# A change to a kernel

A Trainium2 kernel in Tile for eight cores. Each change is traced through the code before it is run; then its result is given, and at the end why.

## The inputs

From the reference program:

~~~python
kernel_name = 'mk_conv_attn_hybrid_d2_conv_nchw512_r2_86bd14'
~~~

The reference program's inputs, by name, type and shape, before any split over the cores:

~~~text
x: bfloat16 [4, 256, 32, 32]
L0_conv_norm_gamma: bfloat16 [256]
L0_conv_norm_beta: bfloat16 [256]
L0_conv_wq: bfloat16 [256, 256]
L0_conv_bq: bfloat16 [256]
L0_conv_wk: bfloat16 [256, 256]
L0_conv_bk: bfloat16 [256]
L0_conv_wv: bfloat16 [256, 256]
L0_conv_bv: bfloat16 [256]
L0_conv_wp: bfloat16 [256, 256]
L0_conv_bp: bfloat16 [256]
L1_attn_q_w: bfloat16 [256, 256]
L1_attn_k_w: bfloat16 [256, 256]
L1_attn_v_w: bfloat16 [256, 256]
L1_attn_o_w: bfloat16 [256, 256]
L1_attn_gate_w: bfloat16 [512, 256]
L1_attn_up_w: bfloat16 [512, 256]
L1_attn_down_w: bfloat16 [256, 512]
L1_attn_norm1_w: bfloat16 [256]
L1_attn_norm2_w: bfloat16 [256]
L1_ffn_gate_w: bfloat16 [8, 256]
L1_ffn_w1: bfloat16 [8, 1024, 256]
L1_ffn_b1: bfloat16 [8, 1024]
L1_ffn_w2: bfloat16 [8, 256, 1024]
L1_ffn_b2: bfloat16 [8, 256]
~~~

## The kernel

This version passes the check below. Parts that the changes do not touch are left out, as marked.

~~~python
import numpy as np
import concourse.bass as bass
import concourse.tile as tile
from concourse import mybir
from concourse.libnrt import (
    TRN2_NUM_CORES_PER_NODE as NODE,
    PhysicalAddress,
    get_dma_mask_from_physical,
    logical_to_physical_core_id,
)
F32 = mybir.dt.float32
F16 = mybir.dt.float16
BF16 = mybir.dt.bfloat16
I32 = mybir.dt.int32
NTL = 15
U32 = mybir.dt.uint32
ALU = mybir.AluOpType
ACTF = mybir.ActivationFunctionType
AX = mybir.AxisListType
P = 128
MX = 1.0 - 1e-5
EPS32 = 1.1920928955078125e-07
def input_shard_spec():
    return {
        "x": (("core_a", "core_b"), None, None, None),
        "L1_ffn_w1": (("core_a", "core_b", "hbm"), None, None),
        "L1_ffn_w2": (("core_a", "core_b", "hbm"), None, None),
    }
def kernel(tc, ins, outs):
    nc = tc.nc
    out = outs[0]
    groups = [list(range(8))]
# ... lines 33 to 44 left out
    with ExitStack() as st:
# ... lines 46 to 50 left out
        KEEP = {"vis", "ident_f", "ident", "identb", "ones", "one8", "tri", "iota8", "iotaj", "iotas", "thr", "tokid",
                "mhalf", "xm", "i8f", "wk_", "r4", "r4i", "b1T", "w_b2", "wmgT", "t1", "mv1", "every"}
        def T(shape, dt=F32, name=None, tag=None, bufs=None):
            kw = {}
            if bufs is not None:
                kw["bufs"] = bufs
            return (sb if name in KEEP else pool["cur"]).tile(shape, dt, name=name, tag=tag or name, **kw)
        def PA(shape, dt=F32, name="pa"):
            return ps.tile(shape, dt, name=name, tag="pa", bufs=2)
        def PB(shape, dt=F32, name="pb"):
            return ps.tile(shape, dt, name=name, tag="pb", bufs=3)
        def PW(shape, dt=F32, name="pw"):
            return ps.tile(shape, dt, name=name, tag="pw", bufs=1)
        def p2p(arm):
            first = arm.logical - arm.logical % 8
            me = arm.pa.phys
            def send(cl, dst, src, sem, to):
                there = logical_to_physical_core_id(first + to, arm.node_id_4, trn_type="TRN2")
                pa = PhysicalAddress.from_phys(there, node_id=arm.node_id_4)
                mask = get_dma_mask_from_physical(me, there)
                cl.remote_dma(dst, src, remote_sem=sem, pid=pa.pnc, routing_id=pa.rid, dma_engine_mask=mask)
                return bin(mask).count("1")
            return arm.logical % 8, send
        pid = nc.partition_id()
        c_idx = pid % 2
        nc_idx = 1 - c_idx
        nc.scalar.preload_act_table_set("natural_log_exp_and_others")
        xsb = T([P, 2, 1024], BF16, "xsb", tag="g1")
        xin = ins["x"][0].rearrange("(cc p) h w -> p cc (h w)", p=P)
        for cc in range(2):
            nc.sync.dma_start(out=xsb[:, cc], in_=xin[:, cc])
        def load_col(name, eng):
            t = T([P, 2], BF16, "c_" + name)
            with nc.allow_non_contiguous_dma(reason="tiny"):
                eng.dma_start(out=t[:], in_=ins[name].rearrange("(r p) -> p r", p=P), allow_slow_non_contiguous=True)
            return t
        def load_row(name):
            t = T([1, 256], BF16, "r_" + name)
            nc.gpsimd.dma_start(out=t[:], in_=ins[name].rearrange("(a b) -> a b", a=1))
            return t
        def load_w(name, rows, cols, eng, src=None, tag=None):
            t = T([P, rows // P, cols], BF16, "w_" + name, tag=tag)
            s = ins[name] if src is None else src
            eng.dma_start(out=t[:], in_=s.rearrange("(r p) c -> p r c", p=P))
            return t
# ... lines 96 to 100 left out
        beta = load_col("L0_conv_norm_beta", nc.scalar)
        wp0 = load_w("L0_conv_wp", 256, 256, nc.sync)
        wv0 = load_w("L0_conv_wv", 256, 256, nc.sync)
        wq0 = load_w("L0_conv_wq", 256, 256, nc.sync)
        wk0 = load_w("L0_conv_wk", 256, 256, nc.sync)
        bq = load_col("L0_conv_bq", nc.sync)
        bv = load_col("L0_conv_bv", nc.sync)
        w1_own = load_w("L1_ffn_w1", 1024, 256, nc.sync, ins["L1_ffn_w1"][0], tag="g7")
        w2_own = load_w("L1_ffn_w2", 256, 1024, nc.sync, ins["L1_ffn_w2"][0])
        mhalf = T([P, 16], F32, "mhalf")
        nc.gpsimd.memset(mhalf[:], -0.5)
        bp_row = load_row("L0_conv_bp")
        vis = T([P, 4], F32, "vis")
        nc.gpsimd.dma_start(out=vis[:], in_=vis_d[bass.ds(c_idx, 1)].squeeze(0))
        n1_row = load_row("L1_attn_norm1_w")
        n2_row = load_row("L1_attn_norm2_w")
        wqa = load_w("L1_attn_q_w", 256, 256, nc.sync)
        wka = load_w("L1_attn_k_w", 256, 256, nc.sync)
        wva = load_w("L1_attn_v_w", 256, 256, nc.sync)
        woa = load_w("L1_attn_o_w", 256, 256, nc.sync)
        wga = load_w("L1_attn_gate_w", 512, 256, nc.sync)
        wua = load_w("L1_attn_up_w", 512, 256, nc.sync)
        wda = load_w("L1_attn_down_w", 256, 512, nc.sync)
        wmg = T([8, 256], BF16, "wmg")
        nc.sync.dma_start(out=wmg[:], in_=ins["L1_ffn_gate_w"][:, :])
        b1_nat = T([64, 128], BF16, "b1_nat")
        nc.sync.dma_start(out=b1_nat[:], in_=ins["L1_ffn_b1"].rearrange("e (t h) -> (e t) h", h=P))
        b2_sb = T([8, 256], BF16, "w_b2")
        nc.sync.dma_start(out=b2_sb[:], in_=ins["L1_ffn_b2"][:, :])
        stats = T([P, 2, 2, 6], F32, "stats")
        mv = T([P, 2, 2], F32, "mv")
# ... lines 132 to 137 left out
        nc.vector.tensor_add(mv[:, :, 1], mv[:, :, 1], msq[:])
        pg = PB([P, 2, 2])
        nc.tensor.matmul(pg[:], grp[:], mv[:], start=True, stop=True)
        gst = T([P, 2, 2], F32, "gst")
        nc.vector.tensor_copy(gst[:], pg[:])
        gvar = T([P, 2], F32, "gvar")
        nc.vector.tensor_mul(gvar[:], gst[:, :, 0], gst[:, :, 0])
        nc.vector.tensor_sub(gvar[:], gst[:, :, 1], gvar[:])
        nc.vector.tensor_scalar(gvar[:], gvar[:], 0.0, 1e-6, ALU.max, ALU.add)
        grstd = T([P, 2], F32, "grstd")
        nc.scalar.activation(grstd[:], gvar[:], ACTF.Ln)
        nc.scalar.activation(grstd[:], grstd[:], ACTF.Exp, scale=-0.5)
        ga = T([P, 2], F32, "ga")
        nc.vector.tensor_mul(ga[:], grstd[:], gamma[:])
        gb = T([P, 2], F32, "gb")
        nc.vector.tensor_mul(gb[:], gst[:, :, 0], ga[:])
        nc.vector.tensor_sub(gb[:], beta[:], gb[:])
        hn = T([P, 2, 1024], F16, "hn", tag="g2")
        for cc in range(2):
            nc.vector.tensor_scalar(hn[:, cc], xsb[:, cc], ga[:, cc:cc + 1], gb[:, cc:cc + 1], ALU.mult, ALU.add)
        xo = T([P, 2, 4, P], BF16, "xo")
        hno = T([P, 2, 4, P], F16, "hno")
        for src, dst, eng in ((xsb, xo, nc.gpsimd), (hn, hno, nc.vector)):
# ... lines 161 to 166 left out
        ident = T([P, P], F16, "ident")
# ... lines 168 to 178 left out
        trim = T([P, P], F16, "trim")
# ... lines 180 to 190 left out
        evac_flip = [0]
        def evac(dst, src):
            evac_flip[0] ^= 1
            if evac_flip[0]:
                nc.vector.tensor_copy(dst, src)
            else:
                nc.scalar.copy(dst, src)
        def transpose_w(src, R, C, dst, alloc=None):
            per = max(1, 8 // R)
            for c0 in range(0, C, per):
                n = min(per, C - c0)
                pt = (alloc or PW)([P, n, R * P], BF16, "ptw")
                for i in range(n):
                    for r in range(R):
                        nc.tensor.transpose(pt[:, i, r * P:(r + 1) * P], src[:, r, (c0 + i) * P:(c0 + i + 1) * P], identb[:])
                evac(dst[:, c0:c0 + n], pt[:])
        wpT = T([P, 2, 256], F16, "wpT")
        transpose_w(wp0, 2, 2, wpT, PB)
        WT = T([P, 2, 256], F16, "WT")
# ... lines 210 to 214 left out
        AT = T([P, 2, 256], F16, "AT")
# ... lines 216 to 261 left out
        mvt = T([P, 4, 2], F32, "mvt")
        h = T([P, 4, 256], F16, "h")
        hT = T([P, 2, 512], F16, "hT", tag="chan", bufs=2)
        X3 = T([P, 3, 4], F32, "X3")
        qkraw = T([P, 4, 512], F16, "qkraw")
        vraw = T([P, 4, 256], F32, "vraw")
        ss = T([P, 4, 2], F32, "ss")
        sums = T([P, 4, 8], F32, "sums")
        def conv_slot(s):
            pS = PA([P, 1024])
            for hf in range(2):
                for ck in range(2):
                    nc.tensor.matmul(pS[:, hf * 512:(hf + 1) * 512], qp[:, ck, s * P:(s + 1) * P], hn[:, ck, hf * 512:(hf + 1) * 512], start=(ck == 0), stop=(ck == 1))
            nm = T([P, 1], F32, "nm", bufs=2)
            nc.vector.tensor_reduce(nm[:], pS[:], AX.X, ALU.max, negate=True)
            pe_ = T([P, 1024], F16, "pexp", bufs=2)
            den = T([P, 1], F32, "den", bufs=2)
            nc.scalar.activation(pe_[:], pS[:], ACTF.Exp, bias=nm[:], accum_out=den[:])
            pT = PB([P, 8, P], F16, "pT")
            for j in range(8):
                nc.tensor.transpose(pT[:, j], pe_[:, j * P:(j + 1) * P], ident[:])
            pTs = T([P, 8, P], F16, "pTs", bufs=2)
            nc.vector.tensor_copy(pTs[:], pT[:])
            pO = PB([P, 256])
            for j in range(8):
                nc.tensor.matmul(pO[:], pTs[:, j], vp[:, j], start=(j == 0), stop=(j == 7))
            rden = T([P, 1], F32, "rden", bufs=2)
            nc.vector.reciprocal(rden[:], den[:])
            nc.vector.scalar_tensor_tensor(t0[:, s], pO[:], rden[:], xT[:, s], ALU.mult, ALU.add)
            st6 = T([P, 6], F32, "st6", bufs=2)
            nc.vector.bn_stats(st6[:], t0[:, s])
            nc.vector.bn_aggr(mvt[:, s], st6[:])
            nc.vector.scalar_tensor_tensor(h[:, s], t0[:, s], mvt[:, s, 0:1], w1b[:], ALU.subtract, ALU.mult)
        def qkv_slot(s):
            pt = PB([P, 2, P], F16, "phT")
            for d in range(2):
                nc.tensor.transpose(pt[:, d], h[:, s, d * P:(d + 1) * P], ident[:])
            nc.scalar.copy(hT[:, :, s * P:(s + 1) * P], pt[:])
            jk = T([P, 512], F32, "junk", bufs=3)
            nc.scalar.activation(jk[:, 256:512], h[:, s], ACTF.Square, accum_out=X3[:, 2, s:s + 1])
            pqk = PB([P, 512])
            for d in range(2):
                nc.tensor.matmul(pqk[:], hT[:, d, s * P:(s + 1) * P], wTqkv[:, d, 0:512], start=(d == 0), stop=(d == 1))
            pvv = PB([P, 256])
            for d in range(2):
                nc.tensor.matmul(pvv[:], hT[:, d, s * P:(s + 1) * P], wTqkv[:, d, 512:768], start=(d == 0), stop=(d == 1))
            nc.vector.tensor_copy(qkraw[:, s], pqk[:])
            nc.scalar.activation(jk[:, 0:256], pqk[:, 256:512], ACTF.Square)
            jq = T([P, 256], F32, "junkq", bufs=2)
            nc.scalar.activation(jq[:], pqk[:, 0:256], ACTF.Square, accum_out=ss[:, s, 0:1])
            nc.scalar.copy(vraw[:, s], pvv[:])
            nc.vector.tensor_reduce(sums[:, s], jk[:, 0:256].rearrange("p (g d) -> p g d", d=32), AX.X, ALU.add)
        conv_slot(0)
        conv_slot(1)
        qkv_slot(0)
        conv_slot(2)
        qkv_slot(1)
        conv_slot(3)
        qkv_slot(2)
        qkv_slot(3)
        nc.vector.tensor_scalar(X3[:, 0], mvt[:, :, 1], 1e-5, None, ALU.add)
        nc.vector.tensor_scalar(X3[:, 1], mvt[:, :, 1], 1.0 + EPS32, EPS32 * 1e-5, ALU.mult, ALU.add)
        L3 = T([P, 3, 4], F32, "L3")
        nc.vector.tensor_scalar(X3[:, 2], X3[:, 2], 1e-30, None, ALU.max)
        nc.scalar.activation(L3[:], X3[:], ACTF.Ln)
        nc.vector.tensor_sub(L3[:, 2], L3[:, 1], L3[:, 2])
        rr = T([P, 3, 4], F32, "rr")
        nc.scalar.activation(rr[:], L3[:], ACTF.Exp, scale=-0.5)
        n1 = T([P, 4], F32, "n1")
        nc.vector.tensor_scalar(n1[:], rr[:, 2], 0.5, None, ALU.mult)
        sc = T([P, 4], F32, "sc")
        nc.vector.tensor_scalar(sc[:], n1[:], MX, None, ALU.max)
        nc.vector.reciprocal(sc[:], sc[:])
        nc.vector.tensor_scalar(sc[:], sc[:], MX, None, ALU.mult)
        ncl = T([P, 4], F32, "ncl")
        nc.vector.tensor_mul(ncl[:], n1[:], sc[:])
        nc.vector.tensor_scalar(ncl[:], ncl[:], 1e-6, MX, ALU.max, ALU.min)
        om = T([P, 4], F32, "om")
        nc.vector.tensor_scalar(om[:], ncl[:], -1.0, 1.0, ALU.mult, ALU.add)
        nc.vector.reciprocal(om[:], om[:])
        op_ = T([P, 4], F32, "op_")
        nc.vector.scalar_tensor_tensor(op_[:], ncl[:], 1.0, om[:], ALU.add, ALU.mult)
        at = T([P, 4], F32, "at")
        nc.scalar.activation(at[:], op_[:], ACTF.Ln)
        fsc = T([P, 4], F32, "fsc")
        nc.vector.reciprocal(fsc[:], ncl[:])
        nc.vector.scalar_tensor_tensor(fsc[:], fsc[:], 0.25, sc[:], ALU.mult, ALU.mult)
        nc.vector.tensor_mul(fsc[:], fsc[:], rr[:, 1])
        nc.vector.tensor_mul(fsc[:], fsc[:], at[:])
        fb = fsc[:].unsqueeze(2).to_broadcast([P, 4, 2])
        nc.vector.tensor_reduce(ss[:, :, 1], sums[:], AX.X, ALU.add)
        nc.vector.tensor_scalar(ss[:], ss[:], 1e-30, None, ALU.max)
        no = T([P, 4, 2], F32, "no")
        nc.scalar.activation(no[:], ss[:], ACTF.Ln)
        nc.scalar.activation(no[:], no[:], ACTF.Exp, scale=0.5)
        nc.vector.tensor_mul(no[:], no[:], fb)
        nq = T([P, 4, 2], F32, "nq")
        nc.vector.tensor_scalar(nq[:], no[:], 1e-6, None, ALU.max)
        th = T([P, 4, 2], F32, "th")
        nc.vector.tensor_scalar(th[:], nq[:], 40.0, None, ALU.min)
        nc.scalar.activation(th[:], th[:], ACTF.Exp, scale=2.0)
        nc.vector.tensor_scalar(th[:], th[:], 1.0, None, ALU.add)
        nc.vector.reciprocal(th[:], th[:])
        nc.vector.tensor_scalar(th[:], th[:], -2.0, 1.0, ALU.mult, ALU.add)
        rnq = T([P, 4, 2], F32, "rnq")
        nc.vector.reciprocal(rnq[:], nq[:])
        g = T([P, 4, 2], F32, "g")
        nc.vector.tensor_mul(g[:], th[:], rnq[:])
        ne = T([P, 4, 2], F32, "ne")
        nc.vector.tensor_mul(ne[:], g[:], no[:])
        nc.vector.tensor_scalar(ne[:], ne[:], MX, None, ALU.max)
        nc.vector.reciprocal(ne[:], ne[:])
        nc.vector.scalar_tensor_tensor(g[:], ne[:], MX, g[:], ALU.mult, ALU.mult)
        nc.vector.tensor_mul(g[:], g[:], fb)
        KV = 1024 + 4 * 264
        kv_own = T([P, KV], F16, "kv_own")
        qT = T([P, 2, 512], F16, "qT")
        dg = T([P, 2, 4, P], F16, "dg")
        kview = kv_own[:, 0:1024].rearrange("p (d t) -> p d t", d=2)
        for a, dst in ((0, qT), (1, kview)):
            for s in range(4):
                nc.vector.tensor_scalar(dg[:, a, s], ident[:], g[:, s, a:a + 1], None, ALU.mult)
            for d in range(2):
                pt = PB([P, 512], F32, "pqt")
                for s in range(4):
                    nc.tensor.matmul(pt[:, s * P:(s + 1) * P], qkraw[:, s, a * 256 + d * P:a * 256 + (d + 1) * P], dg[:, a, s], start=True, stop=True)
                evac(dst[:, d], pt[:])
        g2 = T([P, 4], F32, "g2")
        nc.vector.tensor_mul(g2[:], g[:, :, 1], g[:, :, 1])
        k2 = T([P, 4, 8], F32, "k2")
        nc.vector.tensor_mul(k2[:], sums[:], g2[:].unsqueeze(2).to_broadcast([P, 4, 8]))
        ek = T([P, 4, 8], F32, "ek")
        nc.scalar.activation(ek[:], k2[:], ACTF.Exp, scale=-1.0 / float(np.sqrt(32.0)))
        ekr = T([P, 4, 8], F32, "ekr")
        nc.vector.tensor_mul(ekr[:], ek[:], rr[:, 1].unsqueeze(2).to_broadcast([P, 4, 8]))
        vview = kv_own[:, 1024:].rearrange("p (s h d) -> p s h d", s=4, h=8)
        for s in range(4):
            nc.vector.tensor_mul(vview[:, s, :, 0:32], vraw[:, s].rearrange("p (h d) -> p h d", h=8), ekr[:, s].unsqueeze(2).to_broadcast([P, 8, 32]))
            nc.vector.tensor_copy(vview[:, s, :, 32:33], ek[:, s].unsqueeze(2))
        mine = T([P, 4096], F16, "mine", tag="g4")
        transpose_w(w1_own, 8, 2, mine[:, 0:2048].rearrange("p (a b) -> p a b", a=2))
        transpose_w(w2_own, 2, 8, mine[:, 2048:4096].rearrange("p (a b) -> p a b", a=8))
        every = T([P, 8, 4096], F16, "every")
        with tc.collective(replica_groups=groups, shared_outs=[every[:]], sems=1, stream="w") as cc_:
            (recv,) = cc_.sems
            cc_.remote_dma_broadcast_einops(every[:], mine[:], remote_sem=recv, repeat="R p f -> S p R f")
            cc_.wait_inc(recv, 16, acquire=[every[:]])
        wTo = T([P, 2, 256], F16, "wTo")
        transpose_w(woa, 2, 2, wTo)
        wTg = T([P, 2, 512], F16, "wTg")
        transpose_w(wga, 4, 2, wTg)
        wTu = T([P, 2, 512], F16, "wTu")
        transpose_w(wua, 4, 2, wTu)
# ... lines 415 to 422 left out
        pb1 = PW([P, 64], BF16)
        nc.tensor.transpose(pb1[:], b1_nat[:], identb[:64, :64])
        nc.vector.tensor_copy(b1T[:], pb1[:])
        pr = PW([P, 256])
        nc.tensor.matmul(pr[:], ones_rowb[:], n2_row[:], start=True, stop=True)
        nc.scalar.copy(w2b[:], pr[:])
        kv_oth = T([P, KV], F16, "kv_oth")
        with tc.collective(replica_groups=groups, shared_outs=[kv_oth[:]], sems=1, stream="kv") as cl:
            for arm in tc.SwitchCoreId([mybir.EngineType.Pool], n=4 * NODE):
                rank, send = p2p(arm)
                send(cl, kv_oth[:], kv_own[:], cl.sems[0], rank ^ 1)
            cl.wait_inc(cl.sems[0], 16, acquire=[kv_oth[:]])
        psctx.close()
        psctx = ExitStack()
        ps = psctx.enter_context(tc.psum_pool(name="psB", bufs=1, reuse_waits="tile"))
        def PC(shape, dt=F32, name="pc"):
            return ps.tile(shape, dt, name=name, tag="pc", bufs=4)
        ln = T([P, 4, 256], F32, "ln", tag="g7")
        for s in range(4):
            nc.gpsimd.tensor_scalar(ln[:, s], t0[:, s], mvt[:, s, 0:1], rr[:, 0, s:s + 1], ALU.subtract, ALU.mult)
        acc = [PC([P, 8, 33], F32, "acc") for _ in range(4)]
        first = [True] * 4
        esc = 2.0 / float(np.sqrt(32.0))
        att = T([P, 4, 256], F16, "att")
        rd = T([P, 4, 8], F32, "rd")
        aT = T([P, 2, 512], F16, "aT", tag="chan", bufs=2)
        h2T = T([P, 2, 512], F16, "h2T", tag="chan", bufs=2)
# ... lines 450 to 454 left out
        r3_exp = []
        def oproj_slot(s):
            bank = PC([P, 512], F32, "ob")
            p1 = bank[:, 0:128].bitcast(F16)
            po = bank[:, 128:384]
            p2 = bank[:, 384:512].bitcast(F16)
            for d in range(2):
                nc.tensor.transpose(p1[:, d * P:(d + 1) * P], att[:, s, d * P:(d + 1) * P], ident[:])
            nc.vector.tensor_copy(aT[:, :, s * P:(s + 1) * P], p1.rearrange("p (d t) -> p d t", d=2))
            for d in range(2):
                nc.tensor.matmul(po, aT[:, d, s * P:(s + 1) * P], wTo[:, d], start=(d == 0), stop=(d == 1), skip_group_check=True)
            nc.vector.tensor_add(x1[:, s], po, ln[:, s])
            jk = T([P, 512], F32, "junk", bufs=3)
            nc.scalar.activation(jk[:, :256], x1[:, s], ACTF.Square, accum_out=ss2[:, s:s + 1])
            nc.vector.tensor_scalar(r3[:, s:s + 1], ss2[:, s:s + 1], 1.0 / 256, EPS32, ALU.mult, ALU.add)
            nc.scalar.activation(r3[:, s:s + 1], r3[:, s:s + 1], ACTF.Ln)
            r3_exp.append(nc.scalar.activation(r3[:, s:s + 1], r3[:, s:s + 1], ACTF.Exp, scale=-0.5))
            nc.vector.scalar_tensor_tensor(h2[:, s], x1[:, s], r3[:, s:s + 1], w2b[:], ALU.mult, ALU.mult)
            nc.gpsimd.tensor_add(y1[:, s], x1[:, s], t0[:, s])
            for d in range(2):
                nc.tensor.transpose(p2[:, d * P:(d + 1) * P], h2[:, s, d * P:(d + 1) * P], ident[:])
            nc.vector.tensor_copy(h2T[:, :, s * P:(s + 1) * P], p2.rearrange("p (d t) -> p d t", d=2))
        for srci, kv in ((0, kv_own), (1, kv_oth)):
            kT = kv[:, 0:1024].rearrange("p (d t) -> p d t", d=2)
            vv = kv[:, 1024:].rearrange("p (s h d) -> p s h d", s=4, h=8)
            for sk in range(4):
                n = (4 - sk) * P
                for hp in range(4):
                    hl = [2 * hp, 2 * hp + 1]
                    pS = PA([P, 2, 512])
                    for i, hd in enumerate(hl):
                        d, hh = hd // 4, hd % 4
                        nc.tensor.matmul(pS[:, i, 0:n], kT[32 * hh:32 * hh + 32, d, sk * P:(sk + 1) * P], qT[32 * hh:32 * hh + 32, d, sk * P:512], start=True, stop=True)
                    pe2 = T([P, 2, 512], F16, "pe2", bufs=4)
                    nc.scalar.activation(pe2[:, :, 0:n], pS[:, :, 0:n], ACTF.Exp, scale=esc)
                    if srci == 0:
                        nc.vector.tensor_mul(pe2[:, :, 0:P], pe2[:, :, 0:P], trim[:].unsqueeze(1).to_broadcast([P, 2, P]))
                    else:
                        nc.vector.tensor_scalar(pe2[:, :, 0:P], pe2[:, :, 0:P], vis[:, sk:sk + 1], None, ALU.mult)
                    for i, hd in enumerate(hl):
                        for s in list(range(sk + 1, 4)) + [sk]:
                            last = srci == 1 and sk == s and hd == 7
                            nc.tensor.matmul(acc[s][:, hd], pe2[:, i, (s - sk) * P:(s - sk + 1) * P], vv[:, sk, hd], start=first[s], stop=last, skip_group_check=True)
                            first[s] = False
                if srci == 1:
                    nc.vector.reciprocal(rd[:, sk], acc[sk][:, :, 32])
                    nc.vector.tensor_mul(att[:, sk].rearrange("p (h d) -> p h d", h=8), acc[sk][:, :, 0:32], rd[:, sk].unsqueeze(2).to_broadcast([P, 8, 32]))
                    oproj_slot(sk)
        pre = nc.scalar.preload_act_table_set("silu_and_others")
        tc.add_manual_dep(pre.ins, r3_exp[-1].ins.name, mybir.DependencyInfo(mybir.DependencyClass.NoSync, mybir.DependencyReason.DATA))
        act = T([P, 4, 512], F16, "act", tag="g2")
        for f in range(4):
            pgu = PA([P, 2, 512])
            for i, w in enumerate((wTg, wTu)):
                for d in range(2):
                    nc.tensor.matmul(pgu[:, i], w[:, d, f * P:(f + 1) * P], h2T[:, d], start=(d == 0), stop=(d == 1))
            sg = T([P, 512], F32, "sg", tag="junk", bufs=3)
            nc.scalar.activation(sg[:], pgu[:, 0], ACTF.Silu)
            nc.vector.tensor_mul(act[:, f], sg[:], pgu[:, 1])
        t1 = T([P, 4, 256], F32, "t1")
# ... lines 515 to 518 left out
        for s in range(4):
# ... lines 520 to 525 left out
            nc.vector.bn_aggr(mv1[:, s], st6[:])
            nc.vector.tensor_scalar(r4i[:, s:s + 1], mv1[:, s, 1:2], 1e-5, None, ALU.add)
            nc.gpsimd.tensor_tensor(r4[:, s:s + 1], r4i[:, s:s + 1], mhalf[:, :1], ALU.pow)
            nc.vector.tensor_scalar(xm[:, s], t1[:, s], mv1[:, s, 0:1], r4[:, s:s + 1], ALU.subtract, ALU.mult)
        def to_chan(src, name):
            dst = T([P, 2, 512], F16, name, tag="chan", bufs=2)
            for d in range(2):
                pt = PC([P, 512], F16, "ptc")
                for s in range(4):
                    nc.tensor.transpose(pt[:, s * P:(s + 1) * P], src[:, s, d * P:(d + 1) * P], ident[:])
                evac(dst[:, d], pt[:])
            return dst
        xmT = to_chan(xm, "xmT")
        lg = T([P, 4, 8], F32, "lg")
# ... lines 540 to 546 left out
        for s in range(4):
            nc.vector.max(m8[:, s], lg[:, s])
            nc.vector.max_index(i8[:, s], m8[:, s], lg[:, s])
        i8f = T([P, 4, 2], F32, "i8f")
        nc.vector.tensor_copy(i8f[:], i8[:, :, 0:2])
        dl = T([P, 4], F32, "dl")
        nc.vector.tensor_sub(dl[:], m8[:, :, 0], m8[:, :, 1])
        nc.scalar.activation(dl[:], dl[:], ACTF.Tanh, scale=0.5)
        wk_ = T([P, 4, 2], F32, "wk_")
        nc.vector.tensor_scalar(wk_[:, :, 0], dl[:], 0.5, 0.5, ALU.mult, ALU.add)
        nc.vector.tensor_scalar(wk_[:, :, 1], dl[:], -0.5, 0.5, ALU.mult, ALU.add)
        psctx.close()
        ps = st.enter_context(tc.psum_pool(name="ps2", bufs=1, reuse_waits="tile"))
        sactx.close()
        pool["cur"] = st.enter_context(tc.sbuf_pool(name="sbM", bufs=1, reuse_waits="tile"))
        o_nat = T([P, 8, 2, 512], BF16, "o_nat")
        nc.gpsimd.memset(o_nat[:].rearrange("p a b c -> p (a b c)").bitcast(F32), 0.0)
        def PB(shape, dt=F32, name="pb"):
            return ps.tile(shape, dt, name=name, tag="pb", bufs=3)
        R9 = T([P, 4, 9], F16, "R9")
        nc.vector.tensor_copy(R9[:, :, 0:1], tokid[:].unsqueeze(2))
        oh = T([P, 4, 2, 8], F32, "oh")
        sel = T([P, 4, 8], F16, "sel")
        tmpc = T([P, 4, 2, 8], F32, "tmpc")
        comb = T([P, 4, 8], F32, "comb")
        nc.vector.tensor_tensor(oh[:], iota8[:].unsqueeze(1).unsqueeze(1).to_broadcast([P, 4, 2, 8]), i8f[:].unsqueeze(3).to_broadcast([P, 4, 2, 8]), ALU.is_equal)
        nc.vector.tensor_add(sel[:], oh[:, :, 0], oh[:, :, 1])
        nc.vector.tensor_mul(tmpc[:], oh[:], wk_[:].unsqueeze(3).to_broadcast([P, 4, 2, 8]))
        nc.vector.tensor_add(comb[:], tmpc[:, :, 0], tmpc[:, :, 1])
        nc.vector.tensor_copy(R9[:, :, 1:9], comb[:])
        prk = PB([P, 5, 8])
        for t in range(4):
            nc.tensor.matmul(prk[:, t], tri[:], sel[:, t], start=True, stop=(t == 0), skip_group_check=True)
            for t2 in range(t):
                nc.tensor.matmul(prk[:, t], ones[:], sel[:, t2], start=False, stop=(t2 == t - 1), skip_group_check=True)
        for t in range(4):
            nc.tensor.matmul(prk[:, 4], ones[:], sel[:, t], start=(t == 0), stop=(t == 3), skip_group_check=True)
        cg = T([P, 8, 4], F32, "cg")
        nc.vector.tensor_tensor(cg[:], prk[:, 4].unsqueeze(2).to_broadcast([P, 8, 4]), thr[:].unsqueeze(1).to_broadcast([P, 8, 4]), ALU.is_gt)
        nt = T([P, 8], F32, "nt")
        nc.vector.tensor_reduce(nt[:], cg[:], AX.X, ALU.add)
# ... lines 588 to 609 left out
        S = T([P, 4, NTL * P], F16, "S")
        Sb = T([P, 512], F16, "Sb", bufs=2)
        CH = [(0, P), (P, 3 * P), (512, 512), (1024, 512), (1536, 384)]
        def build_S(c0, n):
            for t in range(4):
                sb_ = T([P, 512], F16, "Sb", bufs=2)
                nc.vector.tensor_scalar(sb_[:, :n], iotas[:, c0:c0 + n], pos[:, t, 1:2], None, ALU.is_equal)
                nc.vector.tensor_scalar(S[:, t, c0:c0 + n], iotas[:, c0:c0 + n], pos[:, t, 0:1], None, ALU.is_equal)
                nc.vector.tensor_add(S[:, t, c0:c0 + n], S[:, t, c0:c0 + n], sb_[:, :n])
# ... lines 619 to 621 left out
        pct = ps.tile([8, 4, P], F32, name="pct", tag="pb", bufs=3)
# ... lines 623 to 625 left out
        oacc = [ps.tile([P, 512], F32, name="oacc%d" % d, tag="oacc%d" % d, bufs=1) for d in range(2)]
# ... lines 627 to 630 left out
        b1g = T([P, NTL, 8], F32, "b1g")
        def build_b1(j):
            evp = nc.gpsimd.value_load(eji[0:1, j:j + 1], min_val=0, max_val=7)
            nc.gpsimd.tensor_copy(b1g[:, j], b1T[:, bass.ds(evp * 8, 8)])
        C = T([P, NTL, 512], F16, "C", tag="g6c")
        xs = {}
        def gather(c0, n):
            px = [ps.tile([P, 512], F32, name="pxs", tag="pb", bufs=3) for _ in range(2)]
# ... lines 639 to 644 left out
            pg = ps.tile([P, 4, 9], F32, name="pG", tag="pb", bufs=3)
# ... lines 646 to 648 left out
            G = T([P, 4, 9], F32, "G", bufs=2)
# ... lines 650 to 658 left out
        def layer1(j):
            xt, i = xs[j]
            ev = nc.tensor.value_load(eji[0:1, j:j + 1], min_val=0, max_val=7)
            ga_ = T([P, 8, P], F16, "gact", bufs=3)
            for q in range(2):
                ph = ps.tile([P, 4, P], F32, name="ph", tag="ph", bufs=3)
                for k in range(4):
                    ht = q * 4 + k
                    for d in range(2):
                        nc.tensor.matmul(ph[:, k], every[:, bass.ds(ev, 1), d * 1024 + ht * P:d * 1024 + (ht + 1) * P].rearrange("p a b -> p (a b)"), xt[:, d, i * P:(i + 1) * P], start=(d == 0), stop=(d == 1), skip_group_check=True)
                    nc.scalar.activation(ga_[:, ht], ph[:, k], ACTF.Gelu, bias=b1g[:, j, ht:ht + 1])
            return ga_, ev
        def layer2(j, ga_, ev):
            py = ps.tile([P, 256], F32, name="py", tag="pb", bufs=3)
            for ht in range(8):
                nc.tensor.matmul(py[:], ga_[:, ht], every[:, bass.ds(ev, 1), 2048 + ht * 256:2048 + (ht + 1) * 256].rearrange("p a b -> p (a b)"), start=(ht == 0), stop=(ht == 7))
            y = T([P, 256], F16, "y", bufs=2)
            nc.vector.tensor_copy(y[:], py[:])
            return y
        def combine(j, y):
            for d in range(2):
                nc.tensor.matmul(oacc[d][:], y[:, d * P:(d + 1) * P], C[:, j], start=False, stop=True, skip_group_check=True)
        NST = 12
# ... lines 682 to 702 left out
        combine(NST - 1, yy)
        def tail(j):
            if j == NTL:
                return
            with tc.If(nreg > j, preferred_fallthrough_block=(j > NST), name="t%d" % j):
                if j == 12:
                    build_S(*CH[4])
                    gather(*CH[4])
                cur = layer1(j)
                yy = layer2(j, *cur)
                combine(j, yy)
                tail(j + 1)
# ... lines 715 to 718 left out
        with tc.collective(replica_groups=groups, shared_outs=[o_nat[:]], sems=8, stream="out") as cl:
            for arm in tc.SwitchCoreId([mybir.EngineType.Pool], n=4 * NODE):
                rank, send = p2p(arm)
                send(cl, o_nat[:, rank].rearrange("p a b -> p (a b)"), oT[:].rearrange("p a b -> p (a b)"), cl.sems[rank], 0)
                if rank == 0:
                    first = arm.logical - arm.logical % 8
                    ph = [logical_to_physical_core_id(first + q, arm.node_id_4, trn_type="TRN2") for q in range(8)]
                    for q in range(8):
                        cl.wait_inc(cl.sems[q], bin(get_dma_mask_from_physical(ph[q], ph[0])).count("1"), acquire=[o_nat[:, q]])
        o_seq = T([P, 4, 2, 8, P], BF16, "o_seq")
        for R in range(8):
# ... lines 730 to 742 left out
~~~

## The check

Each version is built for the chip and then run in the instruction-level simulator with its race detector on. The run must end, and the outputs must be finite and agree with the reference within bounds. A version can fail by a data race, a semaphore race, a deadlock, NaN or inf, wrong values, a read of memory that it has not written, or a refusal by the build. The simulator fills memory that was never written with NaN and refuses most reads of bytes that still belong to an earlier tile. Tile gives a tile its slot at its first write; tiles of one tag take their slots in the order in which the code first writes them, while other ready work may be reordered; a deadlock over slots is found when the kernel is built.

## Change 1, to the kernel above

~~~diff
--- before.py
+++ after.py
@@ -105,8 +105,6 @@
         wk0 = load_w("L0_conv_wk", 256, 256, nc.sync)
         bq = load_col("L0_conv_bq", nc.sync)
         bv = load_col("L0_conv_bv", nc.sync)
-        w1_own = load_w("L1_ffn_w1", 1024, 256, nc.sync, ins["L1_ffn_w1"][0], tag="g7")
-        w2_own = load_w("L1_ffn_w2", 256, 1024, nc.sync, ins["L1_ffn_w2"][0])
         mhalf = T([P, 16], F32, "mhalf")
         nc.gpsimd.memset(mhalf[:], -0.5)
         bp_row = load_row("L0_conv_bp")
@@ -121,6 +119,8 @@
         wga = load_w("L1_attn_gate_w", 512, 256, nc.sync)
         wua = load_w("L1_attn_up_w", 512, 256, nc.sync)
         wda = load_w("L1_attn_down_w", 256, 512, nc.sync)
+        w1_own = load_w("L1_ffn_w1", 1024, 256, nc.sync, ins["L1_ffn_w1"][0], tag="g7")
+        w2_own = load_w("L1_ffn_w2", 256, 1024, nc.sync, ins["L1_ffn_w2"][0])
         wmg = T([8, 256], BF16, "wmg")
         nc.sync.dma_start(out=wmg[:], in_=ins["L1_ffn_gate_w"][:, :])
         b1_nat = T([64, 128], BF16, "b1_nat")
@@ -296,7 +296,7 @@
             pt = PB([P, 2, P], F16, "phT")
             for d in range(2):
                 nc.tensor.transpose(pt[:, d], h[:, s, d * P:(d + 1) * P], ident[:])
-            nc.scalar.copy(hT[:, :, s * P:(s + 1) * P], pt[:])
+            nc.vector.tensor_copy(hT[:, :, s * P:(s + 1) * P], pt[:])
             jk = T([P, 512], F32, "junk", bufs=3)
             nc.scalar.activation(jk[:, 256:512], h[:, s], ACTF.Square, accum_out=X3[:, 2, s:s + 1])
             pqk = PB([P, 512])
@@ -313,99 +313,6 @@
             nc.vector.tensor_reduce(sums[:, s], jk[:, 0:256].rearrange("p (g d) -> p g d", d=32), AX.X, ALU.add)
         conv_slot(0)
         conv_slot(1)
-        qkv_slot(0)
-        conv_slot(2)
-        qkv_slot(1)
-        conv_slot(3)
-        qkv_slot(2)
-        qkv_slot(3)
-        nc.vector.tensor_scalar(X3[:, 0], mvt[:, :, 1], 1e-5, None, ALU.add)
-        nc.vector.tensor_scalar(X3[:, 1], mvt[:, :, 1], 1.0 + EPS32, EPS32 * 1e-5, ALU.mult, ALU.add)
-        L3 = T([P, 3, 4], F32, "L3")
-        nc.vector.tensor_scalar(X3[:, 2], X3[:, 2], 1e-30, None, ALU.max)
-        nc.scalar.activation(L3[:], X3[:], ACTF.Ln)
-        nc.vector.tensor_sub(L3[:, 2], L3[:, 1], L3[:, 2])
-        rr = T([P, 3, 4], F32, "rr")
-        nc.scalar.activation(rr[:], L3[:], ACTF.Exp, scale=-0.5)
-        n1 = T([P, 4], F32, "n1")
-        nc.vector.tensor_scalar(n1[:], rr[:, 2], 0.5, None, ALU.mult)
-        sc = T([P, 4], F32, "sc")
-        nc.vector.tensor_scalar(sc[:], n1[:], MX, None, ALU.max)
-        nc.vector.reciprocal(sc[:], sc[:])
-        nc.vector.tensor_scalar(sc[:], sc[:], MX, None, ALU.mult)
-        ncl = T([P, 4], F32, "ncl")
-        nc.vector.tensor_mul(ncl[:], n1[:], sc[:])
-        nc.vector.tensor_scalar(ncl[:], ncl[:], 1e-6, MX, ALU.max, ALU.min)
-        om = T([P, 4], F32, "om")
-        nc.vector.tensor_scalar(om[:], ncl[:], -1.0, 1.0, ALU.mult, ALU.add)
-        nc.vector.reciprocal(om[:], om[:])
-        op_ = T([P, 4], F32, "op_")
-        nc.vector.scalar_tensor_tensor(op_[:], ncl[:], 1.0, om[:], ALU.add, ALU.mult)
-        at = T([P, 4], F32, "at")
-        nc.scalar.activation(at[:], op_[:], ACTF.Ln)
-        fsc = T([P, 4], F32, "fsc")
-        nc.vector.reciprocal(fsc[:], ncl[:])
-        nc.vector.scalar_tensor_tensor(fsc[:], fsc[:], 0.25, sc[:], ALU.mult, ALU.mult)
-        nc.vector.tensor_mul(fsc[:], fsc[:], rr[:, 1])
-        nc.vector.tensor_mul(fsc[:], fsc[:], at[:])
-        fb = fsc[:].unsqueeze(2).to_broadcast([P, 4, 2])
-        nc.vector.tensor_reduce(ss[:, :, 1], sums[:], AX.X, ALU.add)
-        nc.vector.tensor_scalar(ss[:], ss[:], 1e-30, None, ALU.max)
-        no = T([P, 4, 2], F32, "no")
-        nc.scalar.activation(no[:], ss[:], ACTF.Ln)
-        nc.scalar.activation(no[:], no[:], ACTF.Exp, scale=0.5)
-        nc.vector.tensor_mul(no[:], no[:], fb)
-        nq = T([P, 4, 2], F32, "nq")
-        nc.vector.tensor_scalar(nq[:], no[:], 1e-6, None, ALU.max)
-        th = T([P, 4, 2], F32, "th")
-        nc.vector.tensor_scalar(th[:], nq[:], 40.0, None, ALU.min)
-        nc.scalar.activation(th[:], th[:], ACTF.Exp, scale=2.0)
-        nc.vector.tensor_scalar(th[:], th[:], 1.0, None, ALU.add)
-        nc.vector.reciprocal(th[:], th[:])
-        nc.vector.tensor_scalar(th[:], th[:], -2.0, 1.0, ALU.mult, ALU.add)
-        rnq = T([P, 4, 2], F32, "rnq")
-        nc.vector.reciprocal(rnq[:], nq[:])
-        g = T([P, 4, 2], F32, "g")
-        nc.vector.tensor_mul(g[:], th[:], rnq[:])
-        ne = T([P, 4, 2], F32, "ne")
-        nc.vector.tensor_mul(ne[:], g[:], no[:])
-        nc.vector.tensor_scalar(ne[:], ne[:], MX, None, ALU.max)
-        nc.vector.reciprocal(ne[:], ne[:])
-        nc.vector.scalar_tensor_tensor(g[:], ne[:], MX, g[:], ALU.mult, ALU.mult)
-        nc.vector.tensor_mul(g[:], g[:], fb)
-        KV = 1024 + 4 * 264
-        kv_own = T([P, KV], F16, "kv_own")
-        qT = T([P, 2, 512], F16, "qT")
-        dg = T([P, 2, 4, P], F16, "dg")
-        kview = kv_own[:, 0:1024].rearrange("p (d t) -> p d t", d=2)
-        for a, dst in ((0, qT), (1, kview)):
-            for s in range(4):
-                nc.vector.tensor_scalar(dg[:, a, s], ident[:], g[:, s, a:a + 1], None, ALU.mult)
-            for d in range(2):
-                pt = PB([P, 512], F32, "pqt")
-                for s in range(4):
-                    nc.tensor.matmul(pt[:, s * P:(s + 1) * P], qkraw[:, s, a * 256 + d * P:a * 256 + (d + 1) * P], dg[:, a, s], start=True, stop=True)
-                evac(dst[:, d], pt[:])
-        g2 = T([P, 4], F32, "g2")
-        nc.vector.tensor_mul(g2[:], g[:, :, 1], g[:, :, 1])
-        k2 = T([P, 4, 8], F32, "k2")
-        nc.vector.tensor_mul(k2[:], sums[:], g2[:].unsqueeze(2).to_broadcast([P, 4, 8]))
-        ek = T([P, 4, 8], F32, "ek")
-        nc.scalar.activation(ek[:], k2[:], ACTF.Exp, scale=-1.0 / float(np.sqrt(32.0)))
-        ekr = T([P, 4, 8], F32, "ekr")
-        nc.vector.tensor_mul(ekr[:], ek[:], rr[:, 1].unsqueeze(2).to_broadcast([P, 4, 8]))
-        vview = kv_own[:, 1024:].rearrange("p (s h d) -> p s h d", s=4, h=8)
-        for s in range(4):
-            nc.vector.tensor_mul(vview[:, s, :, 0:32], vraw[:, s].rearrange("p (h d) -> p h d", h=8), ekr[:, s].unsqueeze(2).to_broadcast([P, 8, 32]))
-            nc.vector.tensor_copy(vview[:, s, :, 32:33], ek[:, s].unsqueeze(2))
-        mine = T([P, 4096], F16, "mine", tag="g4")
-        transpose_w(w1_own, 8, 2, mine[:, 0:2048].rearrange("p (a b) -> p a b", a=2))
-        transpose_w(w2_own, 2, 8, mine[:, 2048:4096].rearrange("p (a b) -> p a b", a=8))
-        every = T([P, 8, 4096], F16, "every")
-        with tc.collective(replica_groups=groups, shared_outs=[every[:]], sems=1, stream="w") as cc_:
-            (recv,) = cc_.sems
-            cc_.remote_dma_broadcast_einops(every[:], mine[:], remote_sem=recv, repeat="R p f -> S p R f")
-            cc_.wait_inc(recv, 16, acquire=[every[:]])
         wTo = T([P, 2, 256], F16, "wTo")
         transpose_w(woa, 2, 2, wTo)
         wTg = T([P, 2, 512], F16, "wTg")
@@ -426,6 +333,88 @@
         pr = PW([P, 256])
         nc.tensor.matmul(pr[:], ones_rowb[:], n2_row[:], start=True, stop=True)
         nc.scalar.copy(w2b[:], pr[:])
+        qkv_slot(0)
+        conv_slot(2)
+        mine = T([P, 4096], F16, "mine", tag="g4")
+        transpose_w(w1_own, 8, 2, mine[:, 0:2048].rearrange("p (a b) -> p a b", a=2))
+        transpose_w(w2_own, 2, 8, mine[:, 2048:4096].rearrange("p (a b) -> p a b", a=8))
+        every = T([P, 8, 4096], F16, "every")
+        with tc.collective(replica_groups=groups, shared_outs=[every[:]], sems=1, stream="w") as cc_:
+            (recv,) = cc_.sems
+            cc_.remote_dma_broadcast_einops(every[:], mine[:], remote_sem=recv, repeat="R p f -> S p R f")
+            cc_.wait_inc(recv, 16, acquire=[every[:]])
+        qkv_slot(1)
+        conv_slot(3)
+        qkv_slot(2)
+        qkv_slot(3)
+        nc.vector.tensor_scalar(X3[:, 0], mvt[:, :, 1], 1e-5, None, ALU.add)
+        nc.vector.tensor_scalar(X3[:, 1], mvt[:, :, 1], 1.0 + EPS32, EPS32 * 1e-5, ALU.mult, ALU.add)
+        L3 = T([P, 3, 4], F32, "L3")
+        nc.vector.tensor_scalar(X3[:, 2], X3[:, 2], 0.25, 1e-30, ALU.mult, ALU.max)
+        nc.scalar.activation(L3[:], X3[:], ACTF.Ln)
+        nc.vector.tensor_sub(L3[:, 2], L3[:, 1], L3[:, 2])
+        rr = T([P, 3, 4], F32, "rr")
+        nc.scalar.activation(rr[:], L3[:], ACTF.Exp, scale=-0.5)
+        ncl = T([P, 4], F32, "ncl")
+        nc.vector.tensor_scalar(ncl[:], rr[:, 2], 1e-6, MX, ALU.max, ALU.min)
+        pm = T([P, 2, 4], F32, "pm")
+        nc.vector.tensor_scalar(pm[:, 0], ncl[:], 1.0, None, ALU.add)
+        nc.vector.tensor_scalar(pm[:, 1], ncl[:], -1.0, 1.0, ALU.mult, ALU.add)
+        lpm = T([P, 2, 4], F32, "lpm")
+        nc.scalar.activation(lpm[:], pm[:], ACTF.Ln)
+        rn = T([P, 4], F32, "rn")
+        nc.vector.tensor_scalar(rn[:], rr[:, 2], 1e-6, 4.0, ALU.max, ALU.mult)
+        nc.vector.reciprocal(rn[:], rn[:])
+        nc.vector.tensor_mul(rn[:], rn[:], rr[:, 1])
+        fsc = T([P, 4], F32, "fsc")
+        nc.vector.tensor_sub(fsc[:], lpm[:, 0], lpm[:, 1])
+        nc.vector.tensor_mul(fsc[:], fsc[:], rn[:])
+        fb = fsc[:].unsqueeze(2).to_broadcast([P, 4, 2])
+        nc.vector.tensor_reduce(ss[:, :, 1], sums[:], AX.X, ALU.add)
+        nc.vector.tensor_scalar(ss[:], ss[:], 1e-30, None, ALU.max)
+        no = T([P, 4, 2], F32, "no")
+        nc.scalar.activation(no[:], ss[:], ACTF.Ln)
+        nc.scalar.activation(no[:], no[:], ACTF.Exp, scale=0.5)
+        nc.vector.tensor_mul(no[:], no[:], fb)
+        e2 = T([P, 4, 2], F32, "e2")
+        nc.vector.tensor_scalar(e2[:], no[:], 1e-6, 40.0, ALU.max, ALU.min)
+        th = T([P, 4, 2], F32, "th")
+        nc.scalar.activation(th[:], e2[:], ACTF.Exp, scale=2.0)
+        nq = T([P, 4, 2], F32, "nq")
+        nc.vector.tensor_scalar(nq[:], no[:], 1e-6, None, ALU.max)
+        nc.vector.reciprocal(nq[:], nq[:])
+        nc.vector.tensor_mul(nq[:], nq[:], fb)
+        nc.vector.tensor_scalar(th[:], th[:], 1.0, None, ALU.add)
+        nc.vector.reciprocal(th[:], th[:])
+        nc.vector.tensor_scalar(th[:], th[:], -2.0, 1.0, ALU.mult, ALU.add)
+        g = T([P, 4, 2], F32, "g")
+        nc.vector.scalar_tensor_tensor(g[:], th[:], MX, nq[:], ALU.min, ALU.mult)
+        KV = 1024 + 4 * 264
+        kv_own = T([P, KV], F16, "kv_own")
+        qT = T([P, 2, 512], F16, "qT")
+        dg = T([P, 2, 4, P], F16, "dg")
+        kview = kv_own[:, 0:1024].rearrange("p (d t) -> p d t", d=2)
+        for s in range(4):
+            nc.vector.tensor_scalar(dg[:, 0, s], ident[:], g[:, s, 0:1], None, ALU.mult)
+            nc.gpsimd.tensor_scalar(dg[:, 1, s], ident[:], g[:, s, 1:2], None, ALU.mult)
+        for d in range(2):
+            for a, dst in ((0, qT), (1, kview)):
+                pt = PB([P, 512], F32, "pqt")
+                for s in range(4):
+                    nc.tensor.matmul(pt[:, s * P:(s + 1) * P], qkraw[:, s, a * 256 + d * P:a * 256 + (d + 1) * P], dg[:, a, s], start=True, stop=True)
+                evac(dst[:, d], pt[:])
+        g2 = T([P, 4], F32, "g2")
+        nc.vector.tensor_mul(g2[:], g[:, :, 1], g[:, :, 1])
+        k2 = T([P, 4, 8], F32, "k2")
+        nc.vector.tensor_mul(k2[:], sums[:], g2[:].unsqueeze(2).to_broadcast([P, 4, 8]))
+        ek = T([P, 4, 8], F32, "ek")
+        nc.scalar.activation(ek[:], k2[:], ACTF.Exp, scale=-1.0 / float(np.sqrt(32.0)))
+        ekr = T([P, 4, 8], F32, "ekr")
+        nc.vector.tensor_mul(ekr[:], ek[:], rr[:, 1].unsqueeze(2).to_broadcast([P, 4, 8]))
+        vview = kv_own[:, 1024:].rearrange("p (s h d) -> p s h d", s=4, h=8)
+        nc.vector.tensor_copy(vview[:, :, :, 32:33], ek[:].unsqueeze(3))
+        for s in range(4):
+            (nc.gpsimd if s > 1 else nc.vector).tensor_mul(vview[:, s, :, 0:32], vraw[:, s].rearrange("p (h d) -> p h d", h=8), ekr[:, s].unsqueeze(2).to_broadcast([P, 8, 32]))
         kv_oth = T([P, KV], F16, "kv_oth")
         with tc.collective(replica_groups=groups, shared_outs=[kv_oth[:]], sems=1, stream="kv") as cl:
             for arm in tc.SwitchCoreId([mybir.EngineType.Pool], n=4 * NODE):
@@ -474,32 +463,50 @@
             for d in range(2):
                 nc.tensor.transpose(p2[:, d * P:(d + 1) * P], h2[:, s, d * P:(d + 1) * P], ident[:])
             nc.vector.tensor_copy(h2T[:, :, s * P:(s + 1) * P], p2.rearrange("p (d t) -> p d t", d=2))
-        for srci, kv in ((0, kv_own), (1, kv_oth)):
-            kT = kv[:, 0:1024].rearrange("p (d t) -> p d t", d=2)
-            vv = kv[:, 1024:].rearrange("p (s h d) -> p s h d", s=4, h=8)
-            for sk in range(4):
-                n = (4 - sk) * P
-                for hp in range(4):
-                    hl = [2 * hp, 2 * hp + 1]
-                    pS = PA([P, 2, 512])
-                    for i, hd in enumerate(hl):
-                        d, hh = hd // 4, hd % 4
-                        nc.tensor.matmul(pS[:, i, 0:n], kT[32 * hh:32 * hh + 32, d, sk * P:(sk + 1) * P], qT[32 * hh:32 * hh + 32, d, sk * P:512], start=True, stop=True)
-                    pe2 = T([P, 2, 512], F16, "pe2", bufs=4)
-                    nc.scalar.activation(pe2[:, :, 0:n], pS[:, :, 0:n], ACTF.Exp, scale=esc)
-                    if srci == 0:
-                        nc.vector.tensor_mul(pe2[:, :, 0:P], pe2[:, :, 0:P], trim[:].unsqueeze(1).to_broadcast([P, 2, P]))
-                    else:
-                        nc.vector.tensor_scalar(pe2[:, :, 0:P], pe2[:, :, 0:P], vis[:, sk:sk + 1], None, ALU.mult)
-                    for i, hd in enumerate(hl):
-                        for s in list(range(sk + 1, 4)) + [sk]:
-                            last = srci == 1 and sk == s and hd == 7
-                            nc.tensor.matmul(acc[s][:, hd], pe2[:, i, (s - sk) * P:(s - sk + 1) * P], vv[:, sk, hd], start=first[s], stop=last, skip_group_check=True)
-                            first[s] = False
-                if srci == 1:
-                    nc.vector.reciprocal(rd[:, sk], acc[sk][:, :, 32])
-                    nc.vector.tensor_mul(att[:, sk].rearrange("p (h d) -> p h d", h=8), acc[sk][:, :, 0:32], rd[:, sk].unsqueeze(2).to_broadcast([P, 8, 32]))
-                    oproj_slot(sk)
+        units = []
+        for srci in range(2):
+            for sk, nh in ((0, 2), (1, 2), (2, 4), (3, 8)):
+                for h0 in range(0, 8, nh):
+                    units.append((srci, sk, list(range(h0, h0 + nh))))
+        kvs = (kv_own, kv_oth)
+        scores = {}
+        def score(u):
+            srci, sk, hl = units[u]
+            n = (4 - sk) * P
+            nh = len(hl)
+            kT = kvs[srci][:, 0:1024].rearrange("p (d t) -> p d t", d=2)
+            pS = PA([P, nh, 1024 // nh])
+            half = nh // 2
+            for i in range(half):
+                for k in (i, i + half):
+                    hd = hl[k]
+                    d, hh = hd // 4, hd % 4
+                    nc.tensor.matmul(pS[:, k, 0:n], kT[32 * hh:32 * hh + 32, d, sk * P:(sk + 1) * P], qT[32 * hh:32 * hh + 32, d, sk * P:512], start=True, stop=True, skip_group_check=True)
+            scores[u] = pS
+        score(0)
+        score(1)
+        for u, (srci, sk, hl) in enumerate(units):
+            n = (4 - sk) * P
+            nh = len(hl)
+            vv = kvs[srci][:, 1024:].rearrange("p (s h d) -> p s h d", s=4, h=8)
+            pS = scores.pop(u)
+            pe2 = T([P, nh, 1024 // nh], F16, "pe2", bufs=4)
+            nc.scalar.activation(pe2[:, :, 0:n], pS[:, :, 0:n], ACTF.Exp, scale=esc)
+            if u + 2 < len(units):
+                score(u + 2)
+            if srci == 0:
+                nc.vector.tensor_mul(pe2[:, :, 0:P], pe2[:, :, 0:P], trim[:].unsqueeze(1).to_broadcast([P, nh, P]))
+            else:
+                nc.vector.tensor_scalar(pe2[:, :, 0:P], pe2[:, :, 0:P], vis[:, sk:sk + 1], None, ALU.mult)
+            for s in list(range(sk + 1, 4)) + [sk]:
+                for i, hd in enumerate(hl):
+                    last = srci == 1 and sk == s and hd == 7
+                    nc.tensor.matmul(acc[s][:, hd], pe2[:, i, (s - sk) * P:(s - sk + 1) * P], vv[:, sk, hd], start=first[s], stop=last, skip_group_check=True)
+                    first[s] = False
+            if srci == 1 and hl[-1] == 7:
+                nc.vector.reciprocal(rd[:, sk], acc[sk][:, :, 32])
+                nc.vector.tensor_mul(att[:, sk].rearrange("p (h d) -> p h d", h=8), acc[sk][:, :, 0:32], rd[:, sk].unsqueeze(2).to_broadcast([P, 8, 32]))
+                oproj_slot(sk)
         pre = nc.scalar.preload_act_table_set("silu_and_others")
         tc.add_manual_dep(pre.ins, r3_exp[-1].ins.name, mybir.DependencyInfo(mybir.DependencyClass.NoSync, mybir.DependencyReason.DATA))
         act = T([P, 4, 512], F16, "act", tag="g2")
@@ -551,7 +558,9 @@
         nc.vector.tensor_copy(i8f[:], i8[:, :, 0:2])
         dl = T([P, 4], F32, "dl")
         nc.vector.tensor_sub(dl[:], m8[:, :, 0], m8[:, :, 1])
-        nc.scalar.activation(dl[:], dl[:], ACTF.Tanh, scale=0.5)
+        tnh = nc.scalar.activation(dl[:], dl[:], ACTF.Tanh, scale=0.5)
+        pre = nc.scalar.preload_act_table_set("gelu_and_others")
+        tc.add_manual_dep(pre.ins, tnh.ins.name, mybir.DependencyInfo(mybir.DependencyClass.NoSync, mybir.DependencyReason.DATA))
         wk_ = T([P, 4, 2], F32, "wk_")
         nc.vector.tensor_scalar(wk_[:, :, 0], dl[:], 0.5, 0.5, ALU.mult, ALU.add)
         nc.vector.tensor_scalar(wk_[:, :, 1], dl[:], -0.5, 0.5, ALU.mult, ALU.add)
~~~

### Trace

1. The hunks, in order.
   - The `w1_own` (tag g7) and `w2_own` loads move later on the sync queue.
   - In `qkv_slot` the `hT` copy goes from ScalarE to VectorE.
   - The remaining slots, the scalar chain and the "w" collective move after the weight transposes. `mine` (tag g4), `every` and the collective now stand between `conv_slot(2)` and `qkv_slot(1)`.
   - The norm and tanh algebra is rewritten (`pm`, `lpm`, `rn`, `e2`). Half of `dg` and half of the `vview` products go to GpSimd.
   - The attention loop becomes `units`, with `score(u)` two ahead. `pS` (tag pa, bufs 2) is now `[P, nh, 1024 // nh]` with nh 2, 4 or 8, and `pe2` (bufs 4) follows it.
   - A preload of `gelu_and_others` follows the Tanh.

2. Loads. `w1_own` and `w2_own` are still written before `transpose_w(w1_own, 8, 2, ...)` reads them. The next printed g7 tile is `ln`, first written after that transpose. The order of g7 first writes, `w1_own` then `ln`, is unchanged. Closed.

3. `nc.vector.tensor_copy(hT[:, :, s * P:(s + 1) * P], pt[:])` reads PSUM F16 and writes SBUF F16. VectorE may read any dtype from PSUM, and the one input is in PSUM. Closed.

4. Does `mine`, moved ahead of `conv_slot(3)`, wait on a g4 tile that `conv_slot(3)` still reads? In that case the slot would come free only after `conv_slot(3)`'s read. Besides `ident` and what it writes itself, `conv_slot` reads `qp`, `hn`, `vp`, `xT` and `w1b`. `hn` is tag g2. The allocations of the others, and the earlier g4 tile if there is one, are in lines left out. This stays open as a risk and is not a finding.

5. Order of the moved weight work. `wTo`, `wTg` and `wTu` read `woa`, `wga` and `wua`, all loaded above. `w2b` and `b1T` are written earlier than before. `transpose_w` takes one PW tile at a time, evacuated by `evac` before the next needs the slot. The "w" collective still precedes "kv", each with its own semaphore and stream. Closed.

6. Algebra, first part. Before, n1 = 0.5·exp(-0.5(L1 − ln X2)). Now X2 is scaled by 0.25, and exp(0.5·ln 0.25) = 0.5, so `rr[:, 2]` is n1 itself. The old `ncl` was min(n1, MX) clipped below at 1e-6, and the new line gives the same. The old factor was sc/ncl. For n1 below MX this is 1/n1, and above it (MX/n1)/MX = 1/n1. The new `rn` is rr1/(4·max(n1, 1e-6)). ln(1+n) − ln(1−n) equals the old `at`. The constants agree.

7. Algebra, second part. Old g was th/nq, times MX/max(th·no/nq, MX), times fb. With no at or above 1e-6, no/nq = 1, so the product is min(th, MX)/nq·fb, which is what `nc.vector.scalar_tensor_tensor(g[:], th[:], MX, nq[:], ALU.min, ALU.mult)` computes. `e2` is the same clip to [1e-6, 40]. Closed.

8. GpSimd operands. `dg[:, 1, s]`, `ident`, `g`, `vraw` and `ekr` are all SBUF tiles, so no GpSimd instruction touches PSUM. `vview[:, :, :, 32:33]` is [P,4,8,1], as is `ek[:].unsqueeze(3)`. The slots 0 and 1 products run on VectorE and 2 and 3 on GpSimd, over disjoint columns. Closed.

9. Units: per source 4 + 4 + 2 + 1 = 11, so 22 in all. `score(0)` and `score(1)` take both pa slots. In trip 0 the Exp reads `scores[0]`, and only then does `score(2)` reuse slot 0. In trip 10 (source 0, sk 3) `score(12)` is issued. In trip 19 `score(21)` is the last. No tile is asked for while its slot's only reader comes later in program order. `pe2` is always 1024 F16 elements, each fully written over `0:n` before its reads. `n` fits 1024//nh: 512 and 384 in 512, 256 in 256, 128 in 128. Closed.

10. `acc`. `start=first[s]` is true once per bank. Heads 0 and 1 of s = 1 then run one after the other, the second finding clear bits and overwriting. `acc[0]` has its last read at unit 14 (source 1, sk 0, heads 6 and 7), before `oproj_slot(0)` takes a pc slot. Later units have s ≥ sk ≥ 1, so they do not write it. All these matmuls contract over 128 partitions, so they are one row tile. Closed.

11. The banks of `pS`. The tile is 4 KiB per partition, two banks. For nh = 2, `pS[:, k]` is 512 fp32, one bank per head, as the old code had it. For nh = 4 a head takes 256 fp32, so heads 0 and 1 lie in bank 0 and heads 2 and 3 in bank 1. For nh = 8 four heads share a bank.

12. Which part of the array writes them? `kT[32 * hh:32 * hh + 32, ...]` contracts over 32 partitions starting at 32·hh, so hh is the row tile. Unit 8 (sk 2, heads 0 to 3, half 2) issues k = 0, 2, 1, 3:
   - head 0: row tile 0, bank 0, columns 0:256
   - head 2: row tile 2, bank 1
   - head 1: row tile 1, bank 0, columns 256:512
   - head 3: row tile 3, bank 1

   The output covers 128 partitions each time, so heads 0 and 1 share all four quadrants of bank 0.

13. Does anything order head 0 before head 1? Both are TensorE instructions with no consumer between them; the Exp comes after all four. The Trainium skill's TensorE page says that matmuls on different row groups run concurrently, starting about 4 ns apart. At 256 columns each streams for over 100 ns, so head 1 starts well inside head 0. Completion in program order does not keep the writes apart. The skill's PSUM page says that different row tiles must not access one PSUM bank at the same time, that software has to synchronise them, and that breaking this raises `PSUM_COLLISION` or gives silently wrong sums. Disjoint columns do not help. Tile gives two TensorE writes queue order only, which does not suffice across row tiles. `skip_group_check=True` quiets the check on groups and orders nothing.

14. Does the `(i, i + half)` interleave close it? For nh = 8 the order is heads 0, 4, 1, 5, and so on. Heads 0 and 4 share row tile 0 and use different banks, so head 4 must follow head 0 in that tile and head 1 overlaps mostly head 4. The distance there is better, though still not a synchronisation. For nh = 4 the matmul in between, head 2, is on yet another row tile and delays nothing. The conflict stands at unit 8, and again at 9, 19 and 20.

15. The old loop had no such pair: its two heads went to `pS[:, 0]` and `pS[:, 1]`, separate banks, and a slot's reuse waited on the Exp. The condition is therefore new.

16. The gelu preload has a dependency on `tnh` and touches no tile. Closed.

17. Weighing. The algebra, slots and accumulation hold. The two-row-tiles-in-one-bank writes follow from printed lines and recur in every run. They should be met as a PSUM bank conflict at the first sk = 2 unit. The g4 question in step 4, if it did end in a deadlock, would show earlier, at the build, but rests on unseen lines. Forecast: a PSUM bank conflict between score matmuls of different row tiles.

Verdict before the run: it fails with a data race (chance of passing: 27 in 100).

### Result

The version failed with a data race.

~~~text
concourse.bass_interp.WorkerRaceCondition: Worker process crashed during simulation: 1 (exit code 1), 2 (exit code 1), 3 (exit code 1), 5 (exit code 1), 6 (exit code 1)
Worker 1 raised bass_rust.PsumBankConflict: PSUM bank conflict (core 0): PE WRITE(pa_1387) and the earlier PE WRITE(pa_1387) both use PSUM bank 4, partitions 0-31, and nothing orders them: the earlier instruction is PE instruction #617 and engine PE is only synchronized with PE instructions through #587. PSUM collision: two Tensor Engine matmuls from different row tiles (stationary operands at SBUF partitions 0 and 32, tiling mode 32x128) write the same PSUM bank quadrant (partitions 0-127 and 0-127) without ordering. The PE array runs different row tiles of one tiling mode concurrently; on tr [cut]
Prior Instruction I-1388 :  PE Matmult wait:S[Activation_88]>=57 out=[dt.float32@pa_1387_set:[[1024, 128], [1, 256]]] in=[dt.float16@qT_712_set+256:[[1024, 32], [1, 256]], dt.float16@kv_own_711_set+256:[[2080, 32], [1, 128]]] start_tensor_calc=True stop_tensor_calc=True tile_size=(32, 128) tile_position=(0, 0) ldweights=False  layer=timed_kernel
Current Instruction I-1390 :  PE Matmult out=[dt.float32@pa_1387_set+256:[[1024, 128], [1, 256]]] in=[dt.float16@qT_712_set+33024:[[1024, 32], [1, 256]], dt.float16@kv_own_711_set+66816:[[2080, 32], [1, 128]]] start_tensor_calc=True stop_tensor_calc=True tile_size=(32, 128) tile_position=(32, 0) ldweights=False  layer=timed_kernel
Prior Instruction Traceback:
File "kernel.py", line 496, in kernel
score(u + 2)
File "kernel.py", line 484, in score
nc.tensor.matmul(pS[:, k, 0:n], kT[32 * hh:32 * hh + 32, d, sk * P:(sk + 1) * P], qT[32 * hh:32 * hh + 32, d, sk * P:512], start=True, stop=True, skip_group_check=True)
~~~

## Trying a fix

Steps 11 to 14 found it: I-1388 and I-1390 are unit 8's heads 0 and 1, row tiles 0 and 32, in bank 4 of pa_1387. This repair gives each bank one row tile, pairing heads h and h+4; eight heads cannot fit two banks so, hence four.

~~~diff
--- before.py
+++ after.py
@@ -466,7 +466,8 @@
         units = []
         for srci in range(2):
-            for sk, nh in ((0, 2), (1, 2), (2, 4), (3, 8)):
+            for sk, nh in ((0, 2), (1, 2), (2, 4), (3, 4)):
+                heads = list(range(8)) if nh == 2 else [0, 4, 1, 5, 2, 6, 3, 7]
                 for h0 in range(0, 8, nh):
-                    units.append((srci, sk, list(range(h0, h0 + nh))))
+                    units.append((srci, sk, heads[h0:h0 + nh]))
         kvs = (kv_own, kv_oth)
         scores = {}
~~~

Bank 0 then gets heads 0 and 4 or 2 and 6, bank 1 gets 1 and 5 or 3 and 7; queue order suffices within a row tile. Units become 24, with unchanged tile sizes and score(23) issued in trip 21. Head 7 still ends each row, so stop, att and oproj_slot keep their places. The later collectives and GpSimd products, not yet run to the end, are the remaining risk, a modest one. Chance of passing: 84 in 100.

The patched version passed the check.

The pass confirms that one row tile per bank removes the conflict, at sk 2 and at sk 3, and that the rest of the change agrees with the reference; the patched version was not run on a chip. The patch cures the fault: the writes left in one bank share a row tile, whose queue order suffices. It gives up the eight-head unit of sk 3, so the units number 24, not 22.

## Why change 1 failed

The deciding rule is in the message and on the Trainium skill's PSUM page: different row tiles of one tiling mode may not write one bank quadrant without synchronisation, disjoint columns included. Before the change each of a unit's two heads had a bank to itself.

A chip would show the fault too: the PSUM page measures error 1004 at 4 or more fp32 columns per matmul, and here there are 256 (not run).

The trace in hindsight. The forecast was right, and steps 11 to 13 decided it.

Step 14 undercounts: "at unit 8, and again at 9, 19 and 20". By the same rule units 10 and 21 (nh = 8) conflict too, since heads 0 to 3 share one bank on four row tiles. Its "head 1 overlaps mostly head 4" is a guess about timing.

Step 4 rested on left-out lines. The failing version reached simulation, so the g4 order caused no build deadlock. That run stopped before any comparison; the patched version keeps the rewritten algebra of steps 6 and 7 and passed, so its outputs agree with the reference within the bounds.

To carry over. When a change packs several matmul outputs into one PSUM bank, list for each bank the stationary operand's start partitions: outputs from different row tiles of one tiling mode that cover the same quadrant need separate banks, a wait or an explicit drain, even on disjoint columns.
